# A change to a kernel

A Trainium2 kernel in raw Bass. Each change is traced through the code before it is run; then its result is given, and at the end why.

## The inputs

The reference program's inputs, by name, type and shape:

~~~text
x: float32 [64, 64, 256]
cond_1024: float32 [64, 256]
mask_BxS_bk0: bool [64, 64]
L0_cond_ada_w: float32 [256, 768]
L0_cond_ada_b: float32 [768]
L0_cond_ssm_w1: float32 [256, 256]
L0_cond_ssm_b1: float32 [256]
L0_cond_ssm_w2: float32 [256, 256]
L0_cond_ssm_b2: float32 [256]
L0_cond_bwd_w1: float32 [256, 256]
L0_cond_bwd_b1: float32 [256]
L0_cond_bwd_w2: float32 [256, 256]
L0_cond_bwd_b2: float32 [256]
L0_cond_ffada_w: float32 [256, 768]
L0_cond_ffada_b: float32 [768]
L0_cond_ff_w1: float32 [256, 512]
L0_cond_ff_b1: float32 [512]
L0_cond_ff_w2: float32 [512, 256]
L0_cond_ff_b2: float32 [256]
~~~

## The kernel

This version passes the check below.

~~~python
from contextlib import ExitStack
import concourse.bass as bass
from concourse import mybir
ALU = mybir.AluOpType
ACT = mybir.ActivationFunctionType
F32 = mybir.dt.float32
F32R = mybir.dt.float32r
U8 = mybir.dt.uint8
P = 128
D = 256
KD = D // P
H = 512
HC = H // P
NT = 4
BT = NT * P
BW = NT * D
EPS = 1e-6
def build(nc, x, condT, mask, ada_w, ada_b, ssm_w1, ssm_w2, bwd_w1, bwd_w2, b1, b2, ffada_w, ffada_b,
          ff_w1, ff_w2, out):
    TILES = x.shape[1] // D
    NB = TILES // NT
    ALL = 2 * NB
    PAIRS = (NB - 2) // 2
    B = condT.shape[1]
    with ExitStack() as ctx:
        def sb(name, shape, dt=F32):
            return ctx.enter_context(nc.sbuf_tensor(name, shape, dt))
        def sem(name):
            return ctx.enter_context(nc.semaphore(name))
        X = sb("X", [P, TILES * D])
        norm = sb("norm", [P, BW])
        n_hi = [sb(f"n_hi{q}", [P, KD, BT], F32R) for q in range(2)]
        n_lo = [sb(f"n_lo{q}", [P, KD, BT], F32R) for q in range(2)]
        g_hi = [sb(f"g_hi{q}", [P, HC, BT], F32R) for q in range(2)]
        g_lo = [sb(f"g_lo{q}", [P, HC, BT], F32R) for q in range(2)]
        gated = sb("gated", [P, BW])
        w1 = [sb(f"w1_{f}", [P, KD, H]) for f in range(2)]
        w1_hi = [sb(f"w1_hi{f}", [P, KD, H], F32R) for f in range(2)]
        w1_lo = [sb(f"w1_lo{f}", [P, KD, H], F32R) for f in range(2)]
        w2 = [sb(f"w2_{f}", [P, HC, D]) for f in range(2)]
        w2_hi = [sb(f"w2_hi{f}", [P, HC, D], F32R) for f in range(2)]
        w2_lo = [sb(f"w2_lo{f}", [P, HC, D], F32R) for f in range(2)]
        adaw = [sb(f"adaw{f}", [P, KD, 3 * D]) for f in range(2)]
        adab = sb("adab", [1, 2, 3 * D])
        b2s = sb("b2s", [1, 3, D])
        b1s = sb("b1s", [P, 2 * HC])
        ct = sb("ct", [P, KD, B])
        th = sb("th", [P, KD, B])
        silu = sb("silu", [P, KD, P])
        ones = sb("ones", [1, P])
        ident = sb("ident", [P, P])
        shift = [sb(f"shift{f}", [P, D]) for f in range(2)]
        scale1 = [sb(f"scale1_{f}", [P, D]) for f in range(2)]
        gate = [sb(f"gate{f}", [P, D]) for f in range(2)]
        gateb = [sb(f"gateb{f}", [P, D]) for f in range(2)]
        mask8 = sb("mask8", [P, TILES], U8)
        maskf = sb("maskf", [P, TILES])
        stats = sb("stats", [P, NT, 6])
        mv = [sb(f"mv{q}", [P, NT, 2]) for q in range(2)]
        vare = sb("vare", [P, NT])
        mhalf = sb("mhalf", [P, NT])
        rstd = [sb(f"rstd{q}", [P, NT]) for q in range(2)]
        ps_n = ctx.enter_context(nc.psum_tensor("ps_n", [P, KD, BT], F32))
        ps_h = ctx.enter_context(nc.psum_tensor("ps_h", [P, HC, BT], F32))
        ps_o = ctx.enter_context(nc.psum_tensor("ps_o", [P, NT, D], F32))
        s_cond = sem("cond_loaded")
        s_ada = [sem(f"ada_loaded{f}") for f in range(2)]
        s_bias = sem("biases_loaded")
        s_maskl = sem("mask_loaded")
        s_w1l = [sem(f"w1_loaded{f}") for f in range(2)]
        s_w2l = [sem(f"w2_loaded{f}") for f in range(2)]
        s_x = [sem(f"x_loaded{q}") for q in range(2)]
        s_const = sem("ones_set")
        s_id0 = sem("ident_zeroed")
        s_id = sem("ident_ready")
        s_tanh = sem("tanh_ready")
        s_th1 = sem("tanh_plus_one")
        s_silu = sem("silu_ready")
        s_emb = sem("emb_ready")
        s_rows = sem("shift_scale_ready")
        s_gate = sem("gate_ready")
        s_gateb = sem("gateb_ready")
        s_mask = sem("maskf_ready")
        s_wsplit_hi = sem("weights_hi_ready")
        s_wsplit = sem("weights_split")
        s_var = sem("variance_ready")
        s_stat = sem("stats_ready")
        s_aggr = sem("mean_variance_ready")
        s_rstd = sem("rstd_ready")
        s_cent = sem("centred_ready")
        s_norm = sem("norm_ready")
        s_T = sem("transposed")
        s_nhi = sem("n_hi_ready")
        s_nlo = sem("n_lo_ready")
        s_h = sem("hidden_ready")
        s_gelu = sem("gelu_ready")
        s_ghi = sem("g_hi_ready")
        s_glo = sem("g_lo_ready")
        s_o = sem("output_ready")
        s_gated = sem("gated_ready")
        s_upd = sem("update_ready")
        s_res = sem("block_done")
        s_out = [sem(f"y_stored{q}") for q in range(2)]
        block = ctx.enter_context(nc.Block())
        def blk(b):
            return X[:, bass.ds(b * BW, BW)]
        @block.sync
        def _(sp):
            sp.dma_start(ct[:], condT.rearrange("(k p) b -> p k b", p=P)).then_inc(s_cond, 16)
            sp.dma_start(adaw[0][:], ada_w.rearrange("(k p) n -> p k n", p=P)).then_inc(s_ada[0], 16)
            sp.dma_start(X[:, 0:BW], x[:, 0:BW]).then_inc(s_x[0], 16)
            for h, w in enumerate((ssm_w1, bwd_w1)):
                sp.dma_start(w1[0][:, :, h * D:(h + 1) * D],
                             w.rearrange("(k p) n -> p k n", p=P)).then_inc(s_w1l[0], 16)
            sp.dma_start(X[:, BW:2 * BW], x[:, BW:2 * BW]).then_inc(s_x[1], 16)
            for h, w in enumerate((ssm_w2, bwd_w2)):
                sp.dma_start(w2[0][:, 2 * h:2 * h + 2, :],
                             w.rearrange("(k p) n -> p k n", p=P)).then_inc(s_w2l[0], 16)
            sp.dma_start(adaw[1][:], ffada_w.rearrange("(k p) n -> p k n", p=P)).then_inc(s_ada[1], 16)
            with sp.Fori(1, NB // 2) as k:
                for q in range(2):
                    sp.wait_ge(s_x[q], 16 * k)
                    sp.dma_start(X[:, bass.ds((2 * k + q) * BW, BW)],
                                 x[:, bass.ds((2 * k + q) * BW, BW)]).then_inc(s_x[q], 16)
            sp.dma_start(w1[1][:], ff_w1.rearrange("(k p) n -> p k n", p=P)).then_inc(s_w1l[1], 16)
            sp.dma_start(w2[1][:], ff_w2.rearrange("(k p) n -> p k n", p=P)).then_inc(s_w2l[1], 16)
            with sp.Fori(0, NB // 2) as k:
                for q in range(2):
                    sp.wait_ge(s_res, 2 * k + (NB + q + 1))
                    sp.dma_start(out[:, bass.ds((2 * k + q) * BW, BW)],
                                 X[:, bass.ds((2 * k + q) * BW, BW)]).then_inc(s_out[q], 16)
            for q in range(2):
                sp.wait_ge(s_out[q], 16 * (NB // 2))
        @block.gpsimd
        def _(pool):
            nc.gpsimd.memset(ones[:], 1.0).then_inc(s_const, 1)
            nc.gpsimd.memset(mhalf[:], -0.5).then_inc(s_const, 1)
            nc.gpsimd.memset(ident[:], 0.0).then_inc(s_id0, 1)
            pool.wait_ge(s_id0, 1)
            nc.gpsimd.affine_select(out=ident[:], in_=ident[:], compare_op=ALU.not_equal, fill=1.0, base=0,
                                    pattern=[[-1, P]], channel_multiplier=1).then_inc(s_id, 1)
            def reciprocal_std(b, q):
                pool.wait_ge(s_var, b + 1)
                nc.gpsimd.tensor_tensor(rstd[q][:], vare[:], mhalf[:], ALU.pow).then_inc(s_rstd, 1)
            def add_bias(b, f):
                for j in range(2):
                    half = gated[:, 2 * j * D:(2 * j + 2) * D].rearrange("p (t d) -> p t d", d=D)
                    pool.wait_ge(s_gated, 2 * b + (j + 1))
                    nc.gpsimd.tensor_tensor(half, half, gateb[f][:].unsqueeze(1).broadcast_to([P, 2, D]),
                                            ALU.add).then_inc(s_upd, 1)
            pool.wait_ge(s_const, 2)
            reciprocal_std(0, 0)
            pool.wait_ge(s_w1l[0], 32)
            pool.wait_ge(s_wsplit_hi, 1)
            nc.gpsimd.tensor_tensor(w1_lo[0][:], w1[0][:], w1_hi[0][:].bitcast(F32),
                                    ALU.subtract).then_inc(s_wsplit, 1)
            reciprocal_std(1, 1)
            pool.wait_ge(s_wsplit_hi, 2)
            nc.gpsimd.tensor_tensor(w2_lo[0][:], w2[0][:], w2_hi[0][:].bitcast(F32),
                                    ALU.subtract).then_inc(s_wsplit, 1)
            pool.wait_ge(s_gateb, 1)
            def step(i, q, fprev):
                reciprocal_std(i + 2, q)
                add_bias(i - 1, fprev)
            reciprocal_std(2, 0)
            with pool.Fori(0, PAIRS) as k:
                step(2 * k + 1, 1, 0)
                step(2 * k + 2, 0, 0)
            for n, (src, hi, lo, loaded) in enumerate(((w1[1], w1_hi[1], w1_lo[1], s_w1l[1]),
                                                       (w2[1], w2_hi[1], w2_lo[1], s_w2l[1]))):
                pool.wait_ge(loaded, 16)
                nc.gpsimd.tensor_copy(hi[:], src[:]).then_inc(s_wsplit_hi, 1)
                pool.wait_ge(s_wsplit_hi, 3 + n)
                nc.gpsimd.tensor_tensor(lo[:], src[:], hi[:].bitcast(F32), ALU.subtract).then_inc(s_wsplit, 1)
            step(NB - 1, 1, 0)
            step(NB, 0, 0)
            pool.wait_ge(s_gateb, 2)
            with pool.Fori(0, PAIRS - 1) as k:
                step(2 * k + (NB + 1), 1, 1)
                step(2 * k + (NB + 2), 0, 1)
            step(ALL - 3, 1, 1)
            for b in range(ALL - 3, ALL):
                add_bias(b, 1)
        @block.scalar
        def _(act):
            act.dma_start(adab[0:1, 0, :], ada_b).then_inc(s_bias, 16)
            act.dma_start(adab[0:1, 1, :], ffada_b).then_inc(s_bias, 16)
            act.dma_start(b2s[:], b2).then_inc(s_bias, 16)
            act.dma_start(b1s[:], b1).then_inc(s_bias, 16)
            act.dma_start(mask8[:], mask).then_inc(s_maskl, 16)
            act.wait_ge(s_cond, 16)
            nc.scalar.activation(th[:], ct[:], ACT.Tanh, scale=0.5).then_inc(s_tanh, 1)
            act.wait_ge(s_w1l[0], 32)
            nc.scalar.activation(w1_hi[0][:], w1[0][:], ACT.Copy).then_inc(s_wsplit_hi, 1)
            def n_high(b, q):
                act.wait_ge(s_T, b + 1)
                for k in range(KD):
                    nc.scalar.activation(n_hi[q][:, k, :], ps_n[:, k, :], ACT.Copy).then_inc(s_nhi, 1)
            def gelu(i, q, f, c):
                func = (ACT.Gelu, ACT.Gelu_apprx_tanh)[f]
                act.wait_ge(s_h, HC * i + (c + 1))
                nc.scalar.activation(ps_h[:, c, :], ps_h[:, c, :], func,
                                     bias=b1s[:, f * HC + c:f * HC + c + 1]).then_inc(s_gelu, 1)
                act.wait_ge(s_gelu, HC * i + (c + 1))
                nc.scalar.activation(g_hi[q][:, c, :], ps_h[:, c, :], ACT.Copy).then_inc(s_ghi, 1)
            def step(i, q, f, last=False):
                gelu(i, q, f, 0)
                gelu(i, q, f, 1)
                if not last:
                    n_high(i + 1, 1 - q)
                gelu(i, q, f, 2)
                gelu(i, q, f, 3)
            n_high(0, 0)
            act.wait_ge(s_w2l[0], 32)
            nc.scalar.activation(w2_hi[0][:], w2[0][:], ACT.Copy).then_inc(s_wsplit_hi, 1)
            act.wait_ge(s_bias, 64)
            step(0, 0, 0)
            with act.Fori(0, PAIRS) as k:
                step(2 * k + 1, 1, 0)
                step(2 * k + 2, 0, 0)
            step(NB - 1, 1, 0)
            step(NB, 0, 1)
            with act.Fori(0, PAIRS) as k:
                step(2 * k + (NB + 1), 1, 1)
                step(2 * k + (NB + 2), 0, 1)
            step(ALL - 1, 1, 1, last=True)
        @block.vector
        def _(dve):
            def tile_stats(b, f, q, first=False):
                tok = b - NB * f
                if f == 0:
                    dve.wait_ge(s_x[q], 16 if first else 8 * b + (16 - 8 * q))
                else:
                    dve.wait_ge(s_res, b - (NB - 1))
                for t in range(NT):
                    ins = nc.vector.bn_stats(stats[:, t, :], X[:, bass.ds(tok * BW + t * D, D)])
                ins.then_inc(s_stat, 1)
            def variance(b, q):
                for t in range(NT):
                    ins = nc.vector.bn_aggr(mv[q][:, t, :], stats[:, t, :])
                ins.then_inc(s_aggr, 1)
                dve.wait_ge(s_aggr, b + 1)
                nc.vector.tensor_scalar(vare[:], mv[q][:, :, 1], EPS, None, ALU.add).then_inc(s_var, 1)
            def modulate(b, q, f, first=False):
                tok = b - NB * f
                if not first:
                    dve.wait_ge(s_T, b)
                for t in range(NT):
                    ins = nc.vector.scalar_tensor_tensor(
                        norm[:, t * D:(t + 1) * D], X[:, bass.ds(tok * BW + t * D, D)], mv[q][:, t, 0:1],
                        scale1[f][:], ALU.subtract, ALU.mult)
                ins.then_inc(s_cent, 1)
                dve.wait_ge(s_cent, b + 1)
                dve.wait_ge(s_rstd, b + 1)
                for t in range(NT):
                    ins = nc.vector.scalar_tensor_tensor(
                        norm[:, t * D:(t + 1) * D], norm[:, t * D:(t + 1) * D], rstd[q][:, t:t + 1],
                        shift[f][:], ALU.mult, ALU.add)
                ins.then_inc(s_norm, 1)
            def n_low(b, q):
                for k in range(KD):
                    dve.wait_ge(s_nhi, KD * b + (k + 1))
                    nc.vector.tensor_tensor(n_lo[q][:, k, :], ps_n[:, k, :], n_hi[q][:, k, :].bitcast(F32),
                                            ALU.subtract).then_inc(s_nlo, 1)
            def g_low(i, q, c):
                dve.wait_ge(s_ghi, HC * i + (c + 1))
                nc.vector.tensor_tensor(g_lo[q][:, c, :], ps_h[:, c, :], g_hi[q][:, c, :].bitcast(F32),
                                        ALU.subtract).then_inc(s_glo, 1)
            def gate_half(b, f, j, first=False):
                if j == 0 and not first:
                    dve.wait_ge(s_res, b)
                dve.wait_ge(s_o, 2 * b + (j + 1))
                nc.vector.tensor_tensor(
                    gated[:, 2 * j * D:(2 * j + 2) * D].rearrange("p (t d) -> p t d", d=D),
                    ps_o[:, 2 * j:2 * j + 2, :], gate[f][:].unsqueeze(1).broadcast_to([P, 2, D]),
                    ALU.mult).then_inc(s_gated, 1)
            def residual(b, f):
                tok = b - NB * f
                dve.wait_ge(s_upd, 2 * b + 2)
                if f == 0:
                    for t in range(NT):
                        xt = X[:, bass.ds(tok * BW + t * D, D)]
                        ins = nc.vector.scalar_tensor_tensor(xt, gated[:, t * D:(t + 1) * D],
                                                             maskf[:, bass.ds(tok * NT + t, 1)], xt,
                                                             ALU.mult, ALU.add)
                    ins.then_inc(s_res, 1)
                else:
                    nc.vector.tensor_tensor(blk(tok), gated[:], blk(tok), ALU.add).then_inc(s_res, 1)
            def shift_scale_rows(f):
                dve.wait_ge(s_emb, f + 1)
                nc.vector.tensor_scalar(scale1[f][:], ps_h[:, 2 * f, D:2 * D], 1.0, None,
                                        ALU.add).then_inc(s_rows, 1)
                nc.vector.tensor_copy(shift[f][:], ps_h[:, 2 * f, 0:D]).then_inc(s_rows, 1)
            def gate_rows(f):
                nc.vector.tensor_copy(gate[f][:], ps_h[:, 2 * f + 1, 0:D]).then_inc(s_gate, 1)
                dve.wait_ge(s_gate, f + 1)
                nc.vector.tensor_tensor(gateb[f][:], ps_h[:, 2 * f + 1, D:2 * D], gate[f][:],
                                        ALU.mult).then_inc(s_gateb, 1)
            def step(i, q, fprev, fnext, first=False, second=False, last=False, tail=False):
                g_low(i, q, 0)
                if not first and not second:
                    residual(i - 2, fprev[0])
                if not tail:
                    tile_stats(i + 2, fnext, q)
                    dve.wait_ge(s_stat, i + 3)
                g_low(i, q, 1)
                if not tail:
                    variance(i + 2, q)
                if not last:
                    n_low(i + 1, 1 - q)
                if not first:
                    gate_half(i - 1, fprev[1], 0, first=second)
                if not tail:
                    modulate(i + 2, q, fnext)
                g_low(i, q, 2)
                g_low(i, q, 3)
                if not first:
                    gate_half(i - 1, fprev[1], 1)
            def first_variance(b, q):
                tile_stats(b, 0, q, first=True)
                dve.wait_ge(s_stat, b + 1)
                variance(b, q)
            first_variance(0, 0)
            dve.wait_ge(s_tanh, 1)
            nc.vector.tensor_scalar(th[:], th[:], 1.0, 0.5, ALU.add, ALU.mult).then_inc(s_th1, 1)
            dve.wait_ge(s_th1, 1)
            nc.vector.tensor_tensor(silu[:].rearrange("p k (b r) -> p (k b) r", r=P // B),
                                    th[:].rearrange("p k b -> p (k b)").unsqueeze(2).broadcast_to([P, KD * B, P // B]),
                                    ct[:].rearrange("p k b -> p (k b)").unsqueeze(2).broadcast_to([P, KD * B, P // B]),
                                    ALU.mult).then_inc(s_silu, 1)
            shift_scale_rows(0)
            dve.wait_ge(s_rows, 2)
            modulate(0, 0, 0, first=True)
            dve.wait_ge(s_rstd, 1)
            first_variance(1, 1)
            dve.wait_ge(s_maskl, 16)
            nc.vector.tensor_copy(maskf[:], mask8[:]).then_inc(s_mask, 1)
            gate_rows(0)
            n_low(0, 0)
            modulate(1, 1, 0)
            shift_scale_rows(1)
            gate_rows(1)
            dve.wait_ge(s_rows, 4)
            dve.wait_ge(s_mask, 1)
            step(0, 0, (0, 0), 0, first=True)
            step(1, 1, (0, 0), 0, second=True)
            step(2, 0, (0, 0), 0)
            with dve.Fori(1, PAIRS - 1) as k:
                step(2 * k + 1, 1, (0, 0), 0)
                step(2 * k + 2, 0, (0, 0), 0)
            step(NB - 3, 1, (0, 0), 0)
            step(NB - 2, 0, (0, 0), 1)
            step(NB - 1, 1, (0, 0), 1)
            step(NB, 0, (0, 0), 1)
            step(NB + 1, 1, (0, 1), 1)
            step(NB + 2, 0, (1, 1), 1)
            with dve.Fori(1, PAIRS - 1) as k:
                step(2 * k + (NB + 1), 1, (1, 1), 1)
                step(2 * k + (NB + 2), 0, (1, 1), 1)
            step(ALL - 3, 1, (1, 1), 1)
            step(ALL - 2, 0, (1, 1), 1, tail=True)
            step(ALL - 1, 1, (1, 1), 1, tail=True, last=True)
            residual(ALL - 2, 1)
            gate_half(ALL - 1, 1, 0)
            gate_half(ALL - 1, 1, 1)
            residual(ALL - 1, 1)
        @block.tensor
        def _(pe):
            def embed(f):
                pe.wait_ge(s_ada[f], 16)
                for lo, hi, dst in ((0, 2 * D, ps_h[:, 2 * f, :]), (2 * D, 3 * D, ps_h[:, 2 * f + 1, 0:D])):
                    for k in range(KD):
                        nc.tensor.matmul(dst, silu[:, k, :], adaw[f][:, k, lo:hi], start=(k == 0), stop=False)
                    nc.tensor.matmul(dst, ones[:], adab[0:1, f, lo:hi], start=False, stop=True)
                rows = ((0, 1), (2,))[f]
                for r in rows:
                    last = nc.tensor.matmul(ps_h[:, 2 * f + 1, D:2 * D], ones[:], b2s[0:1, r, :],
                                            start=(r == rows[0]), stop=(r == rows[-1]))
                last.then_inc(s_emb, 1)
            def transposes(b, first=False):
                pe.wait_ge(s_norm, b + 1)
                if not first:
                    pe.wait_ge(s_nlo, KD * b)
                for t in range(NT):
                    for k in range(KD):
                        last = nc.tensor.transpose(ps_n[:, k, t * P:(t + 1) * P],
                                                   norm[:, t * D + k * P:t * D + (k + 1) * P], ident[:])
                last.then_inc(s_T, 1)
            def first_product(i, q, f, c, first=False):
                if c == 0:
                    pe.wait_ge(s_nlo, KD * i + KD)
                if not first:
                    pe.wait_ge(s_glo, HC * i + (c + 1 - HC))
                for k in range(KD):
                    for w, n in ((w1_hi[f], n_hi[q]), (w1_hi[f], n_lo[q]), (w1_lo[f], n_hi[q])):
                        last = nc.tensor.matmul(ps_h[:, c, :], w[:, k, c * P:(c + 1) * P], n[:, k, :],
                                                start=(k == 0 and w is w1_hi[f] and n is n_hi[q]),
                                                stop=(k == KD - 1 and w is w1_lo[f]))
                last.then_inc(s_h, 1)
            def second_product(b, q, f, t, first=False):
                if t == 0:
                    pe.wait_ge(s_glo, HC * b + HC)
                if t % 2 == 0 and not first:
                    pe.wait_ge(s_gated, 2 * b + (t // 2 - 1))
                for c in range(HC):
                    for n, (g, w) in enumerate(((g_hi[q], w2_hi[f]), (g_hi[q], w2_lo[f]), (g_lo[q], w2_hi[f]))):
                        last = nc.tensor.matmul(ps_o[:, t, :], g[:, c, t * P:(t + 1) * P], w[:, c, :],
                                                start=(c == 0 and n == 0), stop=(c == HC - 1 and n == 2))
                if t % 2 == 1:
                    last.then_inc(s_o, 1)
            def step(i, q, f, fprev, first=False, second=False, last=False):
                for c in range(HC):
                    first_product(i, q, f, c, first)
                    if c == 1 and not last:
                        transposes(i + 1)
                    if not first:
                        second_product(i - 1, 1 - q, fprev, c, first=second)
            pe.wait_ge(s_const, 2)
            pe.wait_ge(s_bias, 64)
            pe.wait_ge(s_silu, 1)
            embed(0)
            pe.wait_ge(s_id, 1)
            transposes(0, first=True)
            embed(1)
            pe.wait_ge(s_gateb, 2)
            pe.wait_ge(s_wsplit, 1)
            step(0, 0, 0, 0, first=True)
            pe.wait_ge(s_wsplit, 2)
            step(1, 1, 0, 0, second=True)
            step(2, 0, 0, 0)
            with pe.Fori(1, PAIRS) as k:
                step(2 * k + 1, 1, 0, 0)
                step(2 * k + 2, 0, 0, 0)
            step(NB - 1, 1, 0, 0)
            pe.wait_ge(s_wsplit, 4)
            step(NB, 0, 1, 0)
            with pe.Fori(0, PAIRS) as k:
                step(2 * k + (NB + 1), 1, 1, 1)
                step(2 * k + (NB + 2), 0, 1, 1)
            step(ALL - 1, 1, 1, 1, last=True)
            for t in range(NT):
                second_product(ALL - 1, 1, 1, t)
def kernel(**inputs):
    import numpy as np
    import concourse.bacc as bacc
    from concourse import mybir as my
    from concourse.bass_utils import run_bass_kernel_spmd
    a = {k: np.asarray(v) for k, v in inputs.items()}
    L = "L0_cond_"
    cols = lambda v: v.reshape(-1, 128).T
    arrays = {
        "x": a["x"].reshape(128, -1),
        "condT": a["cond_1024"].T,
        "mask": a["mask_BxS_bk0"].reshape(128, -1),
        "ada_w": a[L + "ada_w"], "ada_b": a[L + "ada_b"].reshape(1, -1),
        "ssm_w1": a[L + "ssm_w1"], "ssm_w2": a[L + "ssm_w2"],
        "bwd_w1": a[L + "bwd_w1"], "bwd_w2": a[L + "bwd_w2"],
        "b1": np.concatenate([cols(a[L + n]) for n in ("ssm_b1", "bwd_b1", "ff_b1")], axis=1),
        "b2": np.stack([a[L + n] for n in ("ssm_b2", "bwd_b2", "ff_b2")])[None],
        "ffada_w": a[L + "ffada_w"], "ffada_b": a[L + "ffada_b"].reshape(1, -1),
        "ff_w1": a[L + "ff_w1"], "ff_w2": a[L + "ff_w2"],
    }
    arrays = {k: np.ascontiguousarray(v) for k, v in arrays.items()}
    nc = bacc.Bacc("TRN2", target_bir_lowering=False, num_devices=1)
    args = [nc.dram_tensor(k, v.shape, my.dt.from_np(v.dtype), kind="ExternalInput").ap()
            for k, v in arrays.items()]
    out = nc.dram_tensor("y", arrays["x"].shape, my.dt.float32, kind="ExternalOutput").ap()
    build(nc, *args, out)
    r = run_bass_kernel_spmd(nc, [arrays], core_ids=[0])
    return r.results[0]["y"].reshape(a["x"].shape)
~~~

## The check

Each version is built for the chip and then run in the instruction-level simulator with its race detector on. The run must end, and the outputs must be finite and agree with the reference within bounds. A version can fail by a data race, a semaphore race, a deadlock, NaN or inf, wrong values, a read of memory that it has not written, or a refusal by the build. The simulator fills memory that was never written with NaN and refuses most reads of bytes that still belong to an earlier tile.

## Change 1, to the kernel above

~~~diff
--- before.py
+++ after.py
@@ -15,6 +15,7 @@
 BT = NT * P
 BW = NT * D
 EPS = 1e-6
+WARM = 12
 def build(nc, x, condT, mask, ada_w, ada_b, ssm_w1, ssm_w2, bwd_w1, bwd_w2, b1, b2, ffada_w, ffada_b,
           ff_w1, ff_w2, out):
     TILES = x.shape[1] // D
@@ -28,6 +29,7 @@
         def sem(name):
             return ctx.enter_context(nc.semaphore(name))
         X = sb("X", [P, TILES * D])
+        xhat = sb("xhat", [P, BW])
         norm = sb("norm", [P, BW])
         n_hi = [sb(f"n_hi{q}", [P, KD, BT], F32R) for q in range(2)]
         n_lo = [sb(f"n_lo{q}", [P, KD, BT], F32R) for q in range(2)]
@@ -41,13 +43,13 @@
         w2_hi = [sb(f"w2_hi{f}", [P, HC, D], F32R) for f in range(2)]
         w2_lo = [sb(f"w2_lo{f}", [P, HC, D], F32R) for f in range(2)]
         adaw = [sb(f"adaw{f}", [P, KD, 3 * D]) for f in range(2)]
-        adab = sb("adab", [1, 2, 3 * D])
-        b2s = sb("b2s", [1, 3, D])
+        adab = sb("adab", [P, 2, 3 * D])
+        b2s = sb("b2s", [P, 3, D])
         b1s = sb("b1s", [P, 2 * HC])
         ct = sb("ct", [P, KD, B])
         th = sb("th", [P, KD, B])
         silu = sb("silu", [P, KD, P])
-        ones = sb("ones", [1, P])
+        warm = sb("warm", [P, BT], mybir.dt.bfloat16)
         ident = sb("ident", [P, P])
         shift = [sb(f"shift{f}", [P, D]) for f in range(2)]
         scale1 = [sb(f"scale1_{f}", [P, D]) for f in range(2)]
@@ -57,6 +59,7 @@
         maskf = sb("maskf", [P, TILES])
         stats = sb("stats", [P, NT, 6])
         mv = [sb(f"mv{q}", [P, NT, 2]) for q in range(2)]
+        nmr = [sb(f"nmr{q}", [P, NT]) for q in range(2)]
         vare = sb("vare", [P, NT])
         mhalf = sb("mhalf", [P, NT])
         rstd = [sb(f"rstd{q}", [P, NT]) for q in range(2)]
@@ -65,12 +68,16 @@
         ps_o = ctx.enter_context(nc.psum_tensor("ps_o", [P, NT, D], F32))
         s_cond = sem("cond_loaded")
         s_ada = [sem(f"ada_loaded{f}") for f in range(2)]
-        s_bias = sem("biases_loaded")
+        s_adag = [sem(f"ada_gate_loaded{f}") for f in range(2)]
+        s_bias = sem("b1_loaded")
+        s_adab = sem("ada_b_loaded")
+        s_b2 = sem("b2_loaded")
         s_maskl = sem("mask_loaded")
         s_w1l = [sem(f"w1_loaded{f}") for f in range(2)]
         s_w2l = [sem(f"w2_loaded{f}") for f in range(2)]
         s_x = [sem(f"x_loaded{q}") for q in range(2)]
-        s_const = sem("ones_set")
+        s_const = sem("exponent_set")
+        s_warm = sem("warm_set")
         s_id0 = sem("ident_zeroed")
         s_id = sem("ident_ready")
         s_tanh = sem("tanh_ready")
@@ -87,7 +94,9 @@
         s_stat = sem("stats_ready")
         s_aggr = sem("mean_variance_ready")
         s_rstd = sem("rstd_ready")
-        s_cent = sem("centred_ready")
+        s_nmr = sem("nmr_ready")
+        s_xhat = sem("xhat_ready")
+        s_scaled = sem("scaled_ready")
         s_norm = sem("norm_ready")
         s_T = sem("transposed")
         s_nhi = sem("n_hi_ready")
@@ -107,16 +116,25 @@
         @block.sync
         def _(sp):
             sp.dma_start(ct[:], condT.rearrange("(k p) b -> p k b", p=P)).then_inc(s_cond, 16)
-            sp.dma_start(adaw[0][:], ada_w.rearrange("(k p) n -> p k n", p=P)).then_inc(s_ada[0], 16)
             sp.dma_start(X[:, 0:BW], x[:, 0:BW]).then_inc(s_x[0], 16)
+            sp.dma_start(adaw[0][:, :, 0:2 * D],
+                         ada_w[:, 0:2 * D].rearrange("(k p) n -> p k n", p=P)).then_inc(s_ada[0], 16)
+            sp.dma_start(adab[:, 0, :], ada_b.broadcast_to([P, 3 * D])).then_inc(s_adab, 16)
+            sp.dma_start(adaw[0][:, :, 2 * D:3 * D],
+                         ada_w[:, 2 * D:3 * D].rearrange("(k p) n -> p k n", p=P)).then_inc(s_adag[0], 16)
             for h, w in enumerate((ssm_w1, bwd_w1)):
                 sp.dma_start(w1[0][:, :, h * D:(h + 1) * D],
                              w.rearrange("(k p) n -> p k n", p=P)).then_inc(s_w1l[0], 16)
             sp.dma_start(X[:, BW:2 * BW], x[:, BW:2 * BW]).then_inc(s_x[1], 16)
+            sp.dma_start(b2s[:], b2.broadcast_to([P, 3, D])).then_inc(s_b2, 16)
+            sp.dma_start(adaw[1][:, :, 0:2 * D],
+                         ffada_w[:, 0:2 * D].rearrange("(k p) n -> p k n", p=P)).then_inc(s_ada[1], 16)
+            sp.dma_start(adaw[1][:, :, 2 * D:3 * D],
+                         ffada_w[:, 2 * D:3 * D].rearrange("(k p) n -> p k n", p=P)).then_inc(s_adag[1], 16)
+            sp.dma_start(adab[:, 1, :], ffada_b.broadcast_to([P, 3 * D])).then_inc(s_adab, 16)
             for h, w in enumerate((ssm_w2, bwd_w2)):
                 sp.dma_start(w2[0][:, 2 * h:2 * h + 2, :],
                              w.rearrange("(k p) n -> p k n", p=P)).then_inc(s_w2l[0], 16)
-            sp.dma_start(adaw[1][:], ffada_w.rearrange("(k p) n -> p k n", p=P)).then_inc(s_ada[1], 16)
             with sp.Fori(1, NB // 2) as k:
                 for q in range(2):
                     sp.wait_ge(s_x[q], 16 * k)
@@ -133,7 +151,7 @@
                 sp.wait_ge(s_out[q], 16 * (NB // 2))
         @block.gpsimd
         def _(pool):
-            nc.gpsimd.memset(ones[:], 1.0).then_inc(s_const, 1)
+            nc.gpsimd.memset(warm[:], 0.0).then_inc(s_warm, 1)
             nc.gpsimd.memset(mhalf[:], -0.5).then_inc(s_const, 1)
             nc.gpsimd.memset(ident[:], 0.0).then_inc(s_id0, 1)
             pool.wait_ge(s_id0, 1)
@@ -142,56 +160,82 @@
             def reciprocal_std(b, q):
                 pool.wait_ge(s_var, b + 1)
                 nc.gpsimd.tensor_tensor(rstd[q][:], vare[:], mhalf[:], ALU.pow).then_inc(s_rstd, 1)
-            def add_bias(b, f):
-                for j in range(2):
-                    half = gated[:, 2 * j * D:(2 * j + 2) * D].rearrange("p (t d) -> p t d", d=D)
-                    pool.wait_ge(s_gated, 2 * b + (j + 1))
-                    nc.gpsimd.tensor_tensor(half, half, gateb[f][:].unsqueeze(1).broadcast_to([P, 2, D]),
-                                            ALU.add).then_inc(s_upd, 1)
-            pool.wait_ge(s_const, 2)
+            def add_bias(b, f, j):
+                half = gated[:, 2 * j * D:(2 * j + 2) * D].rearrange("p (t d) -> p t d", d=D)
+                pool.wait_ge(s_gated, 2 * b + (j + 1))
+                nc.gpsimd.tensor_tensor(half, half, gateb[f][:].unsqueeze(1).broadcast_to([P, 2, D]),
+                                        ALU.add).then_inc(s_upd, 1)
+            def add_shift(b, f):
+                nt = norm[:].rearrange("p (t d) -> p t d", d=D)
+                pool.wait_ge(s_scaled, b + 1)
+                nc.gpsimd.tensor_tensor(nt, nt, shift[f][:].unsqueeze(1).broadcast_to([P, NT, D]),
+                                        ALU.add).then_inc(s_norm, 1)
+            pool.wait_ge(s_const, 1)
             reciprocal_std(0, 0)
-            pool.wait_ge(s_w1l[0], 32)
+            reciprocal_std(1, 1)
             pool.wait_ge(s_wsplit_hi, 1)
             nc.gpsimd.tensor_tensor(w1_lo[0][:], w1[0][:], w1_hi[0][:].bitcast(F32),
                                     ALU.subtract).then_inc(s_wsplit, 1)
-            reciprocal_std(1, 1)
+            add_shift(1, 0)
             pool.wait_ge(s_wsplit_hi, 2)
             nc.gpsimd.tensor_tensor(w2_lo[0][:], w2[0][:], w2_hi[0][:].bitcast(F32),
                                     ALU.subtract).then_inc(s_wsplit, 1)
             pool.wait_ge(s_gateb, 1)
-            def step(i, q, fprev):
-                reciprocal_std(i + 2, q)
-                add_bias(i - 1, fprev)
-            reciprocal_std(2, 0)
-            with pool.Fori(0, PAIRS) as k:
-                step(2 * k + 1, 1, 0)
-                step(2 * k + 2, 0, 0)
+            def step(i, q, fprev, fnext, first=False, second=False, tail=False):
+                if not first and not second:
+                    add_bias(i - 2, fprev[0], 1)
+                if not tail:
+                    reciprocal_std(i + 2, q)
+                if not first:
+                    add_bias(i - 1, fprev[1], 0)
+                if not tail:
+                    add_shift(i + 2, fnext)
+            step(0, 0, (0, 0), 0, first=True)
+            step(1, 1, (0, 0), 0, second=True)
+            step(2, 0, (0, 0), 0)
+            with pool.Fori(1, PAIRS - 1) as k:
+                step(2 * k + 1, 1, (0, 0), 0)
+                step(2 * k + 2, 0, (0, 0), 0)
             for n, (src, hi, lo, loaded) in enumerate(((w1[1], w1_hi[1], w1_lo[1], s_w1l[1]),
                                                        (w2[1], w2_hi[1], w2_lo[1], s_w2l[1]))):
                 pool.wait_ge(loaded, 16)
                 nc.gpsimd.tensor_copy(hi[:], src[:]).then_inc(s_wsplit_hi, 1)
                 pool.wait_ge(s_wsplit_hi, 3 + n)
                 nc.gpsimd.tensor_tensor(lo[:], src[:], hi[:].bitcast(F32), ALU.subtract).then_inc(s_wsplit, 1)
-            step(NB - 1, 1, 0)
-            step(NB, 0, 0)
             pool.wait_ge(s_gateb, 2)
-            with pool.Fori(0, PAIRS - 1) as k:
-                step(2 * k + (NB + 1), 1, 1)
-                step(2 * k + (NB + 2), 0, 1)
-            step(ALL - 3, 1, 1)
-            for b in range(ALL - 3, ALL):
-                add_bias(b, 1)
+            step(NB - 3, 1, (0, 0), 0)
+            step(NB - 2, 0, (0, 0), 1)
+            step(NB - 1, 1, (0, 0), 1)
+            step(NB, 0, (0, 0), 1)
+            step(NB + 1, 1, (0, 1), 1)
+            step(NB + 2, 0, (1, 1), 1)
+            with pool.Fori(1, PAIRS - 1) as k:
+                step(2 * k + (NB + 1), 1, (1, 1), 1)
+                step(2 * k + (NB + 2), 0, (1, 1), 1)
+            step(ALL - 3, 1, (1, 1), 1)
+            step(ALL - 2, 0, (1, 1), 1, tail=True)
+            step(ALL - 1, 1, (1, 1), 1, tail=True)
+            add_bias(ALL - 2, 1, 1)
+            add_bias(ALL - 1, 1, 0)
+            add_bias(ALL - 1, 1, 1)
         @block.scalar
         def _(act):
-            act.dma_start(adab[0:1, 0, :], ada_b).then_inc(s_bias, 16)
-            act.dma_start(adab[0:1, 1, :], ffada_b).then_inc(s_bias, 16)
-            act.dma_start(b2s[:], b2).then_inc(s_bias, 16)
+            act.wait_ge(s_cond, 16)
+            nc.scalar.activation(th[:], ct[:], ACT.Tanh, scale=0.5).then_inc(s_tanh, 1)
             act.dma_start(b1s[:], b1).then_inc(s_bias, 16)
             act.dma_start(mask8[:], mask).then_inc(s_maskl, 16)
-            act.wait_ge(s_cond, 16)
-            nc.scalar.activation(th[:], ct[:], ACT.Tanh, scale=0.5).then_inc(s_tanh, 1)
-            act.wait_ge(s_w1l[0], 32)
-            nc.scalar.activation(w1_hi[0][:], w1[0][:], ACT.Copy).then_inc(s_wsplit_hi, 1)
+            def split_hi(dst, src, loaded):
+                act.wait_ge(loaded, 32)
+                nc.scalar.activation(dst[:], src[:], ACT.Copy).then_inc(s_wsplit_hi, 1)
+            def normalise(b, q, f, first=False):
+                tok = b - NB * f
+                act.wait_ge(s_nmr, b + 1)
+                if not first:
+                    act.wait_ge(s_scaled, b)
+                for t in range(NT):
+                    ins = nc.scalar.activation(xhat[:, t * D:(t + 1) * D], X[:, bass.ds(tok * BW + t * D, D)],
+                                               ACT.Identity, bias=nmr[q][:, t:t + 1], scale=rstd[q][:, t:t + 1])
+                ins.then_inc(s_xhat, 1)
             def n_high(b, q):
                 act.wait_ge(s_T, b + 1)
                 for k in range(KD):
@@ -203,27 +247,35 @@
                                      bias=b1s[:, f * HC + c:f * HC + c + 1]).then_inc(s_gelu, 1)
                 act.wait_ge(s_gelu, HC * i + (c + 1))
                 nc.scalar.activation(g_hi[q][:, c, :], ps_h[:, c, :], ACT.Copy).then_inc(s_ghi, 1)
-            def step(i, q, f, last=False):
+            def step(i, q, f, fnext, last=False, tail=False):
                 gelu(i, q, f, 0)
                 gelu(i, q, f, 1)
                 if not last:
                     n_high(i + 1, 1 - q)
+                if not tail:
+                    normalise(i + 2, q, fnext)
                 gelu(i, q, f, 2)
                 gelu(i, q, f, 3)
+            normalise(0, 0, 0, first=True)
+            split_hi(w1_hi[0], w1[0], s_w1l[0])
+            normalise(1, 1, 0)
             n_high(0, 0)
-            act.wait_ge(s_w2l[0], 32)
-            nc.scalar.activation(w2_hi[0][:], w2[0][:], ACT.Copy).then_inc(s_wsplit_hi, 1)
-            act.wait_ge(s_bias, 64)
-            step(0, 0, 0)
-            with act.Fori(0, PAIRS) as k:
-                step(2 * k + 1, 1, 0)
-                step(2 * k + 2, 0, 0)
-            step(NB - 1, 1, 0)
-            step(NB, 0, 1)
-            with act.Fori(0, PAIRS) as k:
-                step(2 * k + (NB + 1), 1, 1)
-                step(2 * k + (NB + 2), 0, 1)
-            step(ALL - 1, 1, 1, last=True)
+            split_hi(w2_hi[0], w2[0], s_w2l[0])
+            act.wait_ge(s_bias, 16)
+            step(0, 0, 0, 0)
+            with act.Fori(0, PAIRS - 1) as k:
+                step(2 * k + 1, 1, 0, 0)
+                step(2 * k + 2, 0, 0, 0)
+            step(NB - 3, 1, 0, 0)
+            step(NB - 2, 0, 0, 1)
+            step(NB - 1, 1, 0, 1)
+            step(NB, 0, 1, 1)
+            with act.Fori(0, PAIRS - 1) as k:
+                step(2 * k + (NB + 1), 1, 1, 1)
+                step(2 * k + (NB + 2), 0, 1, 1)
+            step(ALL - 3, 1, 1, 1)
+            step(ALL - 2, 0, 1, 1, tail=True)
+            step(ALL - 1, 1, 1, 1, tail=True, last=True)
         @block.vector
         def _(dve):
             def tile_stats(b, f, q, first=False):
@@ -241,22 +293,17 @@
                 ins.then_inc(s_aggr, 1)
                 dve.wait_ge(s_aggr, b + 1)
                 nc.vector.tensor_scalar(vare[:], mv[q][:, :, 1], EPS, None, ALU.add).then_inc(s_var, 1)
-            def modulate(b, q, f, first=False):
-                tok = b - NB * f
+            def neg_mean_rstd(b, q):
+                dve.wait_ge(s_rstd, b + 1)
+                nc.vector.scalar_tensor_tensor(nmr[q][:], mv[q][:, :, 0], -1.0, rstd[q][:],
+                                               ALU.mult, ALU.mult).then_inc(s_nmr, 1)
+            def scale_rows(b, f, first=False):
                 if not first:
                     dve.wait_ge(s_T, b)
-                for t in range(NT):
-                    ins = nc.vector.scalar_tensor_tensor(
-                        norm[:, t * D:(t + 1) * D], X[:, bass.ds(tok * BW + t * D, D)], mv[q][:, t, 0:1],
-                        scale1[f][:], ALU.subtract, ALU.mult)
-                ins.then_inc(s_cent, 1)
-                dve.wait_ge(s_cent, b + 1)
-                dve.wait_ge(s_rstd, b + 1)
-                for t in range(NT):
-                    ins = nc.vector.scalar_tensor_tensor(
-                        norm[:, t * D:(t + 1) * D], norm[:, t * D:(t + 1) * D], rstd[q][:, t:t + 1],
-                        shift[f][:], ALU.mult, ALU.add)
-                ins.then_inc(s_norm, 1)
+                dve.wait_ge(s_xhat, b + 1)
+                return nc.vector.tensor_tensor(
+                    norm[:].rearrange("p (t d) -> p t d", d=D), xhat[:].rearrange("p (t d) -> p t d", d=D),
+                    scale1[f][:].unsqueeze(1).broadcast_to([P, NT, D]), ALU.mult).then_inc(s_scaled, 1)
             def n_low(b, q):
                 for k in range(KD):
                     dve.wait_ge(s_nhi, KD * b + (k + 1))
@@ -287,31 +334,44 @@
                 else:
                     nc.vector.tensor_tensor(blk(tok), gated[:], blk(tok), ALU.add).then_inc(s_res, 1)
             def shift_scale_rows(f):
-                dve.wait_ge(s_emb, f + 1)
-                nc.vector.tensor_scalar(scale1[f][:], ps_h[:, 2 * f, D:2 * D], 1.0, None,
+                dve.wait_ge(s_adab, 16 * (f + 1))
+                dve.wait_ge(s_emb, 2 * f + 1)
+                nc.vector.scalar_tensor_tensor(scale1[f][:], ps_h[:, 2 * f, D:2 * D], 1.0, adab[:, f, D:2 * D],
+                                               ALU.add, ALU.add).then_inc(s_rows, 1)
+                nc.vector.tensor_tensor(shift[f][:], ps_h[:, 2 * f, 0:D], adab[:, f, 0:D],
                                         ALU.add).then_inc(s_rows, 1)
-                nc.vector.tensor_copy(shift[f][:], ps_h[:, 2 * f, 0:D]).then_inc(s_rows, 1)
             def gate_rows(f):
-                nc.vector.tensor_copy(gate[f][:], ps_h[:, 2 * f + 1, 0:D]).then_inc(s_gate, 1)
-                dve.wait_ge(s_gate, f + 1)
-                nc.vector.tensor_tensor(gateb[f][:], ps_h[:, 2 * f + 1, D:2 * D], gate[f][:],
-                                        ALU.mult).then_inc(s_gateb, 1)
+                dve.wait_ge(s_emb, 2 * f + 2)
+                nc.vector.tensor_tensor(gate[f][:], ps_h[:, 2 * f + 1, 0:D], adab[:, f, 2 * D:3 * D],
+                                        ALU.add).then_inc(s_gate, 1)
+                dve.wait_ge(s_b2, 16)
+                if f == 0:
+                    nc.vector.tensor_tensor(b2s[:, 0, :], b2s[:, 0, :], b2s[:, 1, :],
+                                            ALU.add).then_inc(s_gate, 1)
+                dve.wait_ge(s_gate, f + 2)
+                nc.vector.tensor_tensor(gateb[f][:], b2s[:, 2 * f, :], gate[f][:], ALU.mult).then_inc(s_gateb, 1)
             def step(i, q, fprev, fnext, first=False, second=False, last=False, tail=False):
-                g_low(i, q, 0)
-                if not first and not second:
-                    residual(i - 2, fprev[0])
                 if not tail:
                     tile_stats(i + 2, fnext, q)
                     dve.wait_ge(s_stat, i + 3)
+                if first:
+                    g_low(i, q, 0)
+                elif second:
+                    g_low(i, q, 0)
+                else:
+                    residual(i - 2, fprev[0])
+                    g_low(i, q, 0)
+                if not tail:
+                    variance(i + 2, q)
                 g_low(i, q, 1)
                 if not tail:
-                    variance(i + 2, q)
+                    neg_mean_rstd(i + 2, q)
                 if not last:
                     n_low(i + 1, 1 - q)
                 if not first:
                     gate_half(i - 1, fprev[1], 0, first=second)
                 if not tail:
-                    modulate(i + 2, q, fnext)
+                    scale_rows(i + 2, fnext)
                 g_low(i, q, 2)
                 g_low(i, q, 3)
                 if not first:
@@ -320,7 +380,6 @@
                 tile_stats(b, 0, q, first=True)
                 dve.wait_ge(s_stat, b + 1)
                 variance(b, q)
-            first_variance(0, 0)
             dve.wait_ge(s_tanh, 1)
             nc.vector.tensor_scalar(th[:], th[:], 1.0, 0.5, ALU.add, ALU.mult).then_inc(s_th1, 1)
             dve.wait_ge(s_th1, 1)
@@ -328,18 +387,25 @@
                                     th[:].rearrange("p k b -> p (k b)").unsqueeze(2).broadcast_to([P, KD * B, P // B]),
                                     ct[:].rearrange("p k b -> p (k b)").unsqueeze(2).broadcast_to([P, KD * B, P // B]),
                                     ALU.mult).then_inc(s_silu, 1)
+            first_variance(0, 0)
+            neg_mean_rstd(0, 0)
             shift_scale_rows(0)
             dve.wait_ge(s_rows, 2)
-            modulate(0, 0, 0, first=True)
-            dve.wait_ge(s_rstd, 1)
+            scale_rows(0, 0, first=True)
+            dve.wait_ge(s_scaled, 1)
+            nc.vector.tensor_tensor(norm[:].rearrange("p (t d) -> p t d", d=D),
+                                    norm[:].rearrange("p (t d) -> p t d", d=D),
+                                    shift[0][:].unsqueeze(1).broadcast_to([P, NT, D]),
+                                    ALU.add).then_inc(s_norm, 1)
             first_variance(1, 1)
+            neg_mean_rstd(1, 1)
+            gate_rows(0)
+            n_low(0, 0)
+            scale_rows(1, 0)
+            shift_scale_rows(1)
+            gate_rows(1)
             dve.wait_ge(s_maskl, 16)
             nc.vector.tensor_copy(maskf[:], mask8[:]).then_inc(s_mask, 1)
-            gate_rows(0)
-            n_low(0, 0)
-            modulate(1, 1, 0)
-            shift_scale_rows(1)
-            gate_rows(1)
             dve.wait_ge(s_rows, 4)
             dve.wait_ge(s_mask, 1)
             step(0, 0, (0, 0), 0, first=True)
@@ -367,16 +433,13 @@
         @block.tensor
         def _(pe):
             def embed(f):
-                pe.wait_ge(s_ada[f], 16)
-                for lo, hi, dst in ((0, 2 * D, ps_h[:, 2 * f, :]), (2 * D, 3 * D, ps_h[:, 2 * f + 1, 0:D])):
+                for lo, hi, dst, loaded in ((0, 2 * D, ps_h[:, 2 * f, :], s_ada[f]),
+                                            (2 * D, 3 * D, ps_h[:, 2 * f + 1, 0:D], s_adag[f])):
+                    pe.wait_ge(loaded, 16)
                     for k in range(KD):
-                        nc.tensor.matmul(dst, silu[:, k, :], adaw[f][:, k, lo:hi], start=(k == 0), stop=False)
-                    nc.tensor.matmul(dst, ones[:], adab[0:1, f, lo:hi], start=False, stop=True)
-                rows = ((0, 1), (2,))[f]
-                for r in rows:
-                    last = nc.tensor.matmul(ps_h[:, 2 * f + 1, D:2 * D], ones[:], b2s[0:1, r, :],
-                                            start=(r == rows[0]), stop=(r == rows[-1]))
-                last.then_inc(s_emb, 1)
+                        last = nc.tensor.matmul(dst, silu[:, k, :], adaw[f][:, k, lo:hi],
+                                                start=(k == 0), stop=(k == KD - 1))
+                    last.then_inc(s_emb, 1)
             def transposes(b, first=False):
                 pe.wait_ge(s_norm, b + 1)
                 if not first:
@@ -391,6 +454,8 @@
                     pe.wait_ge(s_nlo, KD * i + KD)
                 if not first:
                     pe.wait_ge(s_glo, HC * i + (c + 1 - HC))
+                elif c == 2:
+                    pe.wait_ge(s_gateb, 2)
                 for k in range(KD):
                     for w, n in ((w1_hi[f], n_hi[q]), (w1_hi[f], n_lo[q]), (w1_lo[f], n_hi[q])):
                         last = nc.tensor.matmul(ps_h[:, c, :], w[:, k, c * P:(c + 1) * P], n[:, k, :],
@@ -415,14 +480,16 @@
                         transposes(i + 1)
                     if not first:
                         second_product(i - 1, 1 - q, fprev, c, first=second)
-            pe.wait_ge(s_const, 2)
-            pe.wait_ge(s_bias, 64)
+            pe.wait_ge(s_warm, 1)
+            for _ in range(WARM):
+                nc.tensor.matmul(ps_o[:, 0:2, :].rearrange("p t d -> p (t d)"), warm[:, 0:P], warm[:],
+                                 start=True, stop=True)
             pe.wait_ge(s_silu, 1)
             embed(0)
             pe.wait_ge(s_id, 1)
             transposes(0, first=True)
             embed(1)
-            pe.wait_ge(s_gateb, 2)
+            pe.wait_ge(s_gateb, 1)
             pe.wait_ge(s_wsplit, 1)
             step(0, 0, 0, 0, first=True)
             pe.wait_ge(s_wsplit, 2)
~~~

### Trace

1. Hunks in order.
- `WARM`, `xhat` [P,1024] and `warm` [P,512] bf16 are new; `ones` goes; `adab` and `b2s` become 128 partitions wide; `nmr` is added.
- Semaphores: `s_adag`, `s_adab`, `s_b2`, `s_warm`, `s_nmr`, `s_xhat`, `s_scaled` come; `s_cent` goes.
- SP: `adaw` loads are split in column ranges; broadcast loads of `ada_b`, `ffada_b` (both on `s_adab`) and `b2`.
- Pool: `add_bias` by halves, new `add_shift`, new step order.
- ACT: `normalise` writes `xhat`; bias DMAs shrink to `b1s` and `mask8`.
- DVE: `neg_mean_rstd` and `scale_rows` replace `modulate`; the row helpers add biases from `adab` and `b2s`; step is reordered.
- PE: `embed` increments `s_emb` twice; warm matmuls into `ps_o`; `s_gateb` waits are split.

2. Space. Growth is about 5 KiB: `xhat` 4096 B, `warm` 1024 B, `nmr` 32 B, less 512 B for `ones`. `adab` and `b2s` already took their bytes on every partition. The total is not formed here.

3. New operands. The warm matmul writes `ps_o[:, 0:2, :]`, 512 fp32, one bank, M=128. Both operands are bf16 written by the memset under `s_warm`. Nothing reads that result, and the first `second_product` starts each region with `start=True` on the same engine. Legal. `activation(..., ACT.Identity, bias=nmr, scale=rstd)` takes two [P,1] pointers, and computes x·rstd − mean·rstd. `scale1` is (ps+1)+adab with one PSUM input. Pool touches only SBUF. All legal.

4. PSUM banks of `embed`. embed(0) writes banks 0 and 1, embed(1) banks 2 and 3. Can PE write a bank that DVE still reads? `shift_scale_rows(0)` reads bank 0 after `s_emb` 1, while PE writes bank 1. `gate_rows(0)` waits `s_emb` 2. step(0) c=0 and c=1 follow `pe.wait_ge(s_gateb, 1)`, which is after both DVE readers; c=2 waits `s_gateb` 2. For f=1 the waits are `s_emb` 3 and 4. Those counts agree with two increments per embed.

5. `s_gate`. f=0 gives 1 (gate) and 2 (b2s sum), then the wait is 2; f=1 gives 3, wait 3. All from DVE. `gateb[1]` uses `b2s[:, 2, :]`, loaded. Right.

6. `s_norm` has two producers: DVE for block 0, Pool from block 1. Can Pool's increment meet the wait for 1? `add_shift(1,0)` needs `s_scaled` 2; `scale_rows(1)` waits `s_T` 1, which itself needs `s_norm` 1. Ordered by that chain.

7. `norm` and `xhat`. `scale_rows(b)` waits `s_T` b, so transposes(b−1) have read `norm`; it waits `s_xhat` b+1. `normalise(b)` waits `s_scaled` b before overwriting `xhat`. Block 0: DVE waits `s_scaled` 1 before its in-place shift. Middle trip, i=5: Pool's add_shift(7) waits `s_scaled` 8, PE waits `s_norm` 8. Closed by these lines.

8. `vare`, `rstd`, `nmr`, `mv`. Pool reads `vare` for block i+2; the next `variance` comes after `neg_mean_rstd(i+2)` waited `s_rstd` i+3. `rstd[q]` is rewritten after `s_var` i+3, and DVE had waited `s_xhat` i+1 in step i−2, so ACT's reads of block i are done. The same `s_xhat` wait covers `nmr[q]`.

9. Deadlock. Start: DVE silu, PE embed(0), DVE stats(0), Pool rstd, nmr, ACT normalise(0), DVE scale and shift, PE transposes(0). ACT normalise(1) needs `s_nmr` 2 and `s_scaled` 1, both earlier on DVE; then n_high(0). Middle step i: residual(i−2) needs `s_upd` 2i−2, from Pool's first line of step i, fed by gate_half(i−2,1) at the end of DVE step i−1. Pool's add_bias(i−1,0) needs gate_half(i−1,0), which DVE reaches before `scale_rows`. ACT's normalise(i+2) needs nmr, which follows g_low(i,1), fed by gelu 1 already issued. tile_stats(i+2) for f=1 needs `s_res` i+3−NB, at most i−2 for NB of 5 or more. At the tail `tail=True` drops the matching parts on Pool, ACT and DVE, and Pool's last three add_bias lines feed the last residuals. No cycle.

10. `gated`: gate_half j=0 waits `s_res` b, and half 1 comes after it on DVE; add_bias waits `s_gated`. Same counts 2b+j+1. Closes.

11. DMA semaphores, one by one. `s_ada[f]`, `s_adag[f]`, `s_b2`, `s_bias` have one DMA each and a wait for 16. `s_w1l[0]` and `s_w2l[0]` have two each, waited at 32, their full sum. `s_x[q]` has many, but SP waits `s_x[q]` 16·k before issuing the next.

12. `s_adab` has two: `adab[:, 0, :]` near the start and `adab[:, 1, :]` later, each `.then_inc(s_adab, 16)`. The reader is `dve.wait_ge(s_adab, 16 * (f + 1))`, so 16 for f=0. Is the second DMA held until the first has landed, or until DVE has passed the wait? Between them SP issues the gate half of `adaw[0]`, two w1 loads, X, b2 and the two `adaw[1]` loads with no `sp.wait_ge` at all; the first wait on SP is inside the later Fori. So both may be in flight.

13. Consequence. The Trainium skill's DMA page says each of up to 16 engines posts its own +1, completion is not FIFO per issuing engine, and two DMAs in flight on one semaphore let a wait for 16 pass before the first has landed. Twelve increments of the first plus four of the second meet the wait for 16. Then `shift_scale_rows(0)` would read rows of `adab[:, 0, :]` not yet written. Issue order on the SP queue does not close this. The wait for 32 at f=1 is sound; the one for 16 is not.

14. Weighing. Everything among compute engines closes by counts. The standing fault is the shared `s_adab`: its intermediate wait can be met by different increments. It is a property of the program order itself, so a detector should report it whatever the simulated timing; the stale read of `adab` is its consequence and would be met only on unlucky schedules. The forecast is a semaphore race on `s_adab`.

Verdict before the run: it fails with a semaphore race (chance of passing: 9 in 100).

### Result

The version failed with a semaphore race.

~~~text
SemaphoreRace: DVE (I-803) waits for semaphore $106 ada_b_loaded >= 16, which can be met by SP (I-55) (incremented it to 16) and also by SP (I-63) (incremented it to 32): on hardware the wait may pass after either.
~~~

## Trying a fix

Step 12 of the trace found this: I-803 is the f=0 wait on `s_adab`, semaphore $106, and I-55 and I-63 are likely the two `adab` loads that raise it to 16 and 32. A semaphore per `f` separates them; no other printed semaphore repeats the slip.

~~~diff
--- before.py
+++ after.py
@@ -71,5 +71,5 @@
         s_adag = [sem(f"ada_gate_loaded{f}") for f in range(2)]
         s_bias = sem("b1_loaded")
-        s_adab = sem("ada_b_loaded")
+        s_adab = [sem(f"ada_b_loaded{f}") for f in range(2)]
         s_b2 = sem("b2_loaded")
         s_maskl = sem("mask_loaded")
@@ -120,5 +120,5 @@
             sp.dma_start(adaw[0][:, :, 0:2 * D],
                          ada_w[:, 0:2 * D].rearrange("(k p) n -> p k n", p=P)).then_inc(s_ada[0], 16)
-            sp.dma_start(adab[:, 0, :], ada_b.broadcast_to([P, 3 * D])).then_inc(s_adab, 16)
+            sp.dma_start(adab[:, 0, :], ada_b.broadcast_to([P, 3 * D])).then_inc(s_adab[0], 16)
             sp.dma_start(adaw[0][:, :, 2 * D:3 * D],
                          ada_w[:, 2 * D:3 * D].rearrange("(k p) n -> p k n", p=P)).then_inc(s_adag[0], 16)
@@ -132,5 +132,5 @@
             sp.dma_start(adaw[1][:, :, 2 * D:3 * D],
                          ffada_w[:, 2 * D:3 * D].rearrange("(k p) n -> p k n", p=P)).then_inc(s_adag[1], 16)
-            sp.dma_start(adab[:, 1, :], ffada_b.broadcast_to([P, 3 * D])).then_inc(s_adab, 16)
+            sp.dma_start(adab[:, 1, :], ffada_b.broadcast_to([P, 3 * D])).then_inc(s_adab[1], 16)
             for h, w in enumerate((ssm_w2, bwd_w2)):
                 sp.dma_start(w2[0][:, 2 * h:2 * h + 2, :],
@@ -335,5 +335,5 @@
                     nc.vector.tensor_tensor(blk(tok), gated[:], blk(tok), ALU.add).then_inc(s_res, 1)
             def shift_scale_rows(f):
-                dve.wait_ge(s_adab, 16 * (f + 1))
+                dve.wait_ge(s_adab[f], 16)
                 dve.wait_ge(s_emb, 2 * f + 1)
                 nc.vector.scalar_tensor_tensor(scale1[f][:], ps_h[:, 2 * f, D:2 * D], 1.0, adab[:, f, D:2 * D],
~~~

Each wait for 16 now has one DMA behind it, so only the full landing of its own half of `adab` can meet it. `gate_rows(f)` follows on the same engine and is covered too. One semaphore is added, and no wait becomes unreachable. The remaining risk is a fault that the first stop hid, among the new `norm`, `xhat` and `gated` handshakes; their counts close when retraced, so a pass is likely. Chance of passing: 88 in 100.

The patched version passed the check.

The run confirms that separate semaphores remove the reported race and that no later stop shows in the simulator; the patched version was not run on a chip. The patch cures the fault: at f=0 DVE now waits for the landing of `adab[:, 0, :]` alone. Both loads can still be in flight together, so no overlap of theirs is given up, and the change stays whole. The printed code shows no other place to mend.

## Why change 1 failed

A wait below the full sum of two DMAs does not show that the first of them has landed unless the second is ordered after the first has landed or after the wait; the Trainium skill's page on DMA bandwidth and descriptors gives the ground, one completion per engine.

In the earlier kernel both rows shared `s_bias`, but the consumer waited for the full sum, `pe.wait_ge(s_bias, 64)`, which protected them.

The trace in hindsight. The forecast was right, by the right cause. Steps 12 and 13 decided it, and the count of 12 plus 4 is sound. Step 2's figures sum to 4640 bytes, nearer 4.5 KiB than its "about 5 KiB", which decides nothing. Step 12 calls the gate columns of `adaw[0]` a half, but `2 * D:3 * D` is a third of its `3 * D` columns; this decides nothing either. The patched version's pass also bears out that the space left unsummed in step 2 suffices and, in the simulator only, that no deadlock occurs, as step 9 found.

To carry over. When a change moves several DMA loads onto one semaphore, check each wait below the full sum: unless the later load is issued only after the earlier one has landed, as the kernel does for `s_x[q]`, or after that wait has passed, its completions can meet it.
